# A change to a kernel

A Trainium2 kernel in raw Bass. Each change is traced through the code before it is run; then its result is given, and at the end why.

## The inputs

From the reference program:

~~~python
kernel_name = 'mk_hybrid_d1_jaxref_r8_26ca5f'
~~~

The reference program's inputs, by name, type and shape:

~~~text
L0_attn_a_x: float32 [16, 256, 128]
L0_attn_a_log_A_real: float32 [128, 64]
L0_attn_a_A_imag: float32 [128, 64]
L0_attn_a_C_re: float32 [128, 64]
L0_attn_a_C_im: float32 [128, 64]
L0_attn_a_log_dt: float32 [128]
L0_attn_a_D: float32 [128]
L0_attn_a_ln_w: float32 [128]
L0_attn_a_ln_b: float32 [128]
L0_attn_b_Wqkv: float32 [128, 384]
L0_attn_b_Wout: float32 [128, 128]
L0_ffn_gate_w: float32 [128, 8]
L0_ffn_gate_b: float32 [8]
L0_ffn_w1: float32 [8, 128, 512]
L0_ffn_b1: float32 [8, 512]
L0_ffn_w2: float32 [8, 512, 128]
L0_ffn_b2: float32 [8, 128]
L0_ffn_ws1: float32 [128, 512]
L0_ffn_bs1: float32 [512]
L0_ffn_ws2: float32 [512, 128]
L0_ffn_bs2: float32 [128]
~~~

## The kernel

This version passes the check below. Parts that the changes do not touch are left out, as marked.

~~~python
from contextlib import ExitStack
import numpy as np
import concourse.bass as bass
from concourse import mybir
ALU = mybir.AluOpType
ACT = mybir.ActivationFunctionType
AX = mybir.AxisListType
F32 = mybir.dt.float32
F16 = mybir.dt.float16
BF16 = mybir.dt.bfloat16
I32 = mybir.dt.int32
P = 128
D = 128
NB, SEQ = 16, 256
NT = NB * SEQ // P
TPB = SEQ // P
BANK = 512
EPS = 1e-5
NM = 64
LF = 16
NFFT = 2 * SEQ
NFT = NFFT // P
CB = BANK // D
NCG = NB // CB
ROUND = 12582912.0
TWO_PI_HI = 6.28125
TWO_PI_LO = 2 * np.pi - TWO_PI_HI
PI_IN = 3.1415925
NE, HID = 8, 512
NX = NE + 1
MT = HID // P
GT = BANK // P
NG = NT // GT
WS = 1024.0
UN = 8
SLOTS = 2 * NT + NE
ROW = 2 * D + 4
NH, HD = 16, 8
GH, HG = 4, 4
WQ = 64.0
LOGIT = WQ * WQ * HD ** 0.5
LOWEST = -3.0e38
ARENA = 22 * 1024 + 512
class Bag:
    pass
def norm_statistics(dve, link, stats, m):
    me, mo = stats[:, :, 1], stats[:, :, 4]
    se, so = stats[:, :, 2], stats[:, :, 5]
    dve.tensor_tensor(m.a, me, mo, ALU.add)
    dve.tensor_tensor(m.d, me, mo, ALU.subtract)
    link(dve.tensor_tensor(m.s, se, so, ALU.add))
    dve.tensor_scalar(m.mean, m.a, 0.5, None, ALU.mult)
    dve.tensor_tensor(m.q, m.d, m.d, ALU.mult)
    link(dve.tensor_scalar(m.s, m.s, 1.0 / D, EPS, ALU.mult, ALU.add))
    return dve.scalar_tensor_tensor(m.vareps, m.q, 0.25, m.s, ALU.mult, ALU.add)
def rows_of(buffer, first, last):
    m = Bag()
    m.a, m.d, m.s, m.q, m.mean, m.vareps, m.rstd, m.nmr = (buffer[:, i, first:last] for i in range(8))
    return m
def stage_semaphores(nc, ctx, prefix):
    taken = []
    def sem(name):
        taken.append(nc.alloc_semaphore(name=prefix + name))
        return taken[-1]
    def clear():
        nc.clear_and_free_semaphores(taken)
        nc.all_engine_barrier()
    ctx.callback(clear)
    return sem
def conv_stage(nc, t):
    with ExitStack() as ctx:
# ... lines 72 to 74 left out
        def carve(*shape):
            n = int(np.prod(shape))
            v = scratch[:, at[0]:at[0] + n]
            at[0] += n
            if len(shape) == 2:
                v = v.rearrange("p (a b) -> p a b", b=shape[1])
            if len(shape) == 3:
                v = v.rearrange("p (a b c) -> p a b c", b=shape[1], c=shape[2])
            return v
        FW = carve(TPB, NFFT)
        IV = carve(NFT, SEQ)
        PRM = carve(6, D)
        WLN = carve(2, D)
        OFF = carve(4)
        DCOL = carve(1)
        KEEP = carve(2)
        TMP = carve(24, D)
# ... lines 92 to 94 left out
        KCH = carve(SEQ)
        KLAG = carve(TPB, D)
        SPK = carve(4, 2, D)
        KDIG = PHR
        M4 = KQ.rearrange("p a h -> p (a h)").rearrange("p (k n) -> p k n", n=BANK)
        YS = scratch[:, mag_at:mag_at + 2 * NFT * BANK].rearrange("p (k n) -> p k n", n=BANK)
        RN = SINB.rearrange("p a h -> p (a h)").rearrange("p (k n) -> p k n", n=BANK)
        XN = t.XN
# ... lines 103 to 118 left out
        C_RE, C_IM, LAR, AIM, LDT, DT = 2, 3, 0, 1, 4, 5
        @block.sync
        def _(sp):
            sp.dma_start(PRM[:, 0:5, :], t.dram["params"].rearrange("k p h -> p k h")).then_inc(params_in, 16)
            sp.dma_start(OFF, t.dram["offsets"]).then_inc(params_in, 16)
            sp.dma_start(t.RES[:, 0:NT // 2, :], t.dram["x"].rearrange("b (t p) d -> p (b t) d", p=P)[:, 0:NT // 2, :]).then_inc(x_in, 16)
            sp.dma_start(FW, t.dram["fwd"].rearrange("t p f -> p t f")).then_inc(dct_in, 16)
            sp.dma_start(KEEP, t.dram["keep"]).then_inc(dct_in, 16)
            sp.wait_ge(empty_row, 2)
            for tag in "fg":
                sp.dma_start(t.dram["slots" + tag].rearrange("(s p) r -> p s r", p=P),
                             t.EMPTY.bitcast(I32).rearrange("p (o r) -> p o r", o=1).broadcast_to([P, SLOTS, ROW // 2])).then_inc(emptied, 16)
            sp.wait_ge(emptied, 32)
        @block.gpsimd
        def _(pool):
            def link(ins):
                link.n += 1
                ins.then_inc(pool_step, 1)
                pool.wait_ge(pool_step, link.n)
# ... lines 138 to 148 left out
            def sums(g, k):
                pool.wait_ge(prod_ready, 2 * g + k + 1)
                if g >= 2:
                    pool.wait_ge(inv_mm, 2 * (g - 1))
                ys = YS[:, NFT * (g % 2) + k, :]
                yi = YS[:, NFT * (g % 2) + 2 + k, :]
                nc.gpsimd.tensor_tensor(ys, M4[:, 0, :], M4[:, 1, :], ALU.subtract)
                nc.gpsimd.tensor_tensor(yi, M4[:, 2, :], M4[:, 3, :], ALU.add).then_inc(ys_ready, 1)
            def finish(g):
                s = slice(8 * g, 8 * g + 8)
                pool.wait_ge(r_var, g + 1)
                nc.gpsimd.tensor_tensor(m.rstd[:, s], m.vareps[:, s], t.MHALF[:, 0:8], ALU.pow).then_inc(r_rstd, 1)
                for tt in range(TPB):
                    pool.wait_ge(rn_ready, 2 * g + tt + 1)
                    rn = RN[:, 2 * (g % 2) + tt, :].rearrange("p (b h) -> p b h", h=D)
                    res = t.RES[:, 2 * CB * g + tt:2 * CB * (g + 1):2, :]
                    if g == 0 and tt == 0:
                        pool.wait_ge(ln_in, 48)
                    link(nc.gpsimd.tensor_tensor(rn, rn, WLN[:, 0:1, :].broadcast_to([P, CB, D]), ALU.mult))
# ... lines 168 to 176 left out
        def _(act):
# ... lines 178 to 208 left out
            for g in range(NCG):
                act.wait_ge(r_nmr, g + 1)
                for tt in range(TPB):
                    if g >= 2:
                        act.wait_ge(res_ready, 2 * (g - 2) + tt + 1)
# ... lines 214 to 220 left out
        def _(pe):
            def forward(g, k):
                n = 2 * g + k
                if n >= 2:
                    pe.wait_ge(prod_ready, n - 1)
                for i, ft in enumerate((k, 2 + k)):
                    for st in range(TPB):
                        ins = pe.matmul(ps[2 * (n % 2) + i], FW[:, st, P * ft:P * ft + P],
                                        XN[:, 2 * CB * g + st:2 * CB * (g + 1):2, :], start=(st == 0), stop=(st == TPB - 1))
                ins.then_inc(fwd_mm, 1)
            def inverse(g):
                pe.wait_ge(ys_ready, 2 * g + 2)
                for tt in range(TPB):
                    if g >= 1:
                        pe.wait_ge(rn_ready, 2 * (g - 1) + tt + 1)
                    for ft in range(NFT):
                        ins = pe.matmul(ps[6 + tt], IV[:, ft, P * tt:P * tt + P], YS[:, NFT * (g % 2) + ft, :],
                                        start=(ft == 0), stop=(ft == NFT - 1))
                    ins.then_inc(inv_mm, 1)
# ... lines 240 to 251 left out
            pe.wait_ge(kch_sb, 1)
            for i in range(TPB):
                ins = pe.transpose(ps[5][:, D * i:D * i + D], KCH[:, P * i:P * i + P], t.ID)
            ins.then_inc(klag_mm, 1)
            pe.wait_ge(klag_sb, 1)
            for ft in range(NFT):
                for st in range(TPB):
                    ins = pe.matmul(ps[4][:, D * ft:D * ft + D], FW[:, st, P * ft:P * ft + P], KLAG[:, st, :],
                                    start=(st == 0), stop=(st == TPB - 1))
            ins.then_inc(kf_mm, 1)
            pe.wait_ge(xn_ready, 1)
# ... lines 263 to 269 left out
        def _(dve):
            def link(ins):
                link.n += 1
                ins.then_inc(dve_step, 1)
                dve.wait_ge(dve_step, link.n)
            link.n = 0
            tt_, ts, stt = dve.tensor_tensor, dve.tensor_scalar, dve.scalar_tensor_tensor
            def turn_rest(phase, whole):
                link(ts(whole, phase, 1.0 / (2 * np.pi), ROUND, ALU.mult, ALU.add))
                link(ts(whole, whole, -ROUND, None, ALU.add))
                link(stt(phase, whole, -TWO_PI_HI, phase, ALU.mult, ALU.add))
                link(stt(phase, whole, -TWO_PI_LO, phase, ALU.mult, ALU.add))
                return ts(phase, phase, PI_IN, -PI_IN, ALU.min, ALU.max)
            EA, DTC = PRM[:, LAR, :], PRM[:, DT, :]
            AR, R1, R16, E1R, SN = (TMP[:, i, :] for i in (0, 1, 2, 3, 4))
            CS = TMP[:, 5, :]
# ... lines 286 to 305 left out
            CRE, CIM, AIMC = PRM[:, C_RE, :], PRM[:, C_IM, :], PRM[:, AIM, :]
            dve.wait_ge(mags, 1)
            dve.wait_ge(sines, 2)
            EXD = MAG2[:, 1, :]
# ... lines 310 to 352 left out
            FA, FB, FD = SPK[:, 0], SPK[:, 1], SPK[:, 2]
# ... lines 354 to 359 left out
            def wide(f):
                return f.rearrange("p (o h) -> p o h", o=1).broadcast_to([P, CB, D])
            def products(g, k):
                n = 2 * g + k
                dve.wait_ge(fwd_mm, n + 1)
                if n >= 1:
                    dve.wait_ge(ys_ready, n)
                re = ps[2 * (n % 2)].rearrange("p (b h) -> p b h", h=D)
                im = ps[2 * (n % 2) + 1].rearrange("p (b h) -> p b h", h=D)
                out = M4.rearrange("p k (b h) -> p k b h", h=D)
                tt_(out[:, 0], re, wide(FA[:, k, :]), ALU.mult)
                tt_(out[:, 1], im, wide(FB[:, k, :]), ALU.mult)
                tt_(out[:, 2], re, wide(FB[:, k, :]), ALU.mult)
                tt_(out[:, 3], im, wide(FD[:, k, :]), ALU.mult).then_inc(prod_ready, 1)
            def statistics(g):
                for tt in range(TPB):
                    dve.wait_ge(inv_mm, 2 * g + tt + 1)
                    for b in range(CB):
                        ins = dve.bn_stats(t.STATS[:, 4 * tt + b, :], ps[6 + tt][:, D * b:D * b + D])
                link(ins)
                mg = rows_of(t.NRM, NT + 8 * g, NT + 8 * g + 8)
                norm_statistics(dve, link, t.STATS[:, 0:8, :], mg).then_inc(r_var, 1)
                dve.wait_ge(r_rstd, g + 1)
                stt(mg.nmr, mg.mean, -1.0, mg.rstd, ALU.mult, ALU.mult).then_inc(r_nmr, 1)
# ... lines 384 to 389 left out
def weights_stage(nc, t):
    with ExitStack() as ctx:
        sem = stage_semaphores(nc, ctx, "w_")
        STG = t.arena[:, 0:4 * HID].rearrange("p (s n) -> p s n", n=HID)
# ... lines 394 to 403 left out
        BROW = t.arena[0:2, 4096:4096 + NE * HID]
# ... lines 405 to 407 left out
        def slot(i):
            v = STG[:, i % 4, 0:jobs[i][3]]
            return v.rearrange("p (m d) -> p m d", d=D) if len(jobs[i][1].shape) == 3 else v
        @block.sync
        def _(sp):
# ... lines 413 to 425 left out
        def _(pool):
            nc.gpsimd.memset(t.B1P, 0.0).then_inc(fixed, 1)
            nc.gpsimd.memset(t.ONES16, 1.0).then_inc(fixed, 1)
            nc.gpsimd.memset(t.BEFORE, 1.0).then_inc(fixed, 1)
            pool.wait_ge(fixed, 3)
            nc.gpsimd.affine_select(out=t.BEFORE, in_=t.BEFORE, compare_op=ALU.is_gt, fill=0.0, base=0,
                                    pattern=[[1, P]], channel_multiplier=-1).then_inc(fixed, 1)
        @block.scalar
        def _(act):
            nc.scalar.activation(t.ID16, t.ID, ACT.Copy)
            act.wait_ge(b1_in, 32)
            act.wait_ge(fixed, 1)
            nc.scalar.activation(BROW, BROW, ACT.Copy, scale=WS).then_inc(b1_scaled, 1)
            act.wait_ge(b1_scaled, 1)
            nc.scalar.activation(t.B1P[0:2], BROW.rearrange("p (e n) -> p e n", n=HID), ACT.Copy).then_inc(b1_high, 1)
            for i, job in enumerate(jobs):
                act.wait_ge(loaded[i % 4], 16 * (i // 4 + 1))
                nc.scalar.activation(job[1], slot(i), ACT.Copy, scale=job[4]).then_inc(high, 1)
        @block.vector
        def _(dve):
            dve.wait_ge(b1_high, 1)
            dve.scalar_tensor_tensor(t.B1P[0:2], t.B1P[0:2], t.LOW[0:2, 2:3], BROW.rearrange("p (e n) -> p e n", n=HID),
                                     ALU.mult, ALU.add).then_inc(b1_low, 1)
            for i, job in enumerate(jobs):
                dve.wait_ge(high, i + 1)
                dve.scalar_tensor_tensor(job[2], slot(i), job[4], job[1], ALU.mult, ALU.subtract).then_inc(low, 1)
# ... lines 452 to 459 left out
        def _(pool):
            pool.wait_ge(var, 1)
            nc.gpsimd.tensor_tensor(m.rstd, m.vareps, t.MHALF[:, 0:NT], ALU.pow).then_inc(rstd, 1)
        @block.tensor
        def _(pe):
            for g in range(NG):
                pe.wait_ge(xn, g + 1)
                if g >= 4:
                    pe.wait_ge(low, g - 3)
                for j in range(GT):
                    ins = pe.transpose(t.psum[g % 4][:, P * j:P * j + P], t.XN[:, GT * g + j, :], t.ID)
                ins.then_inc(turned, 1)
        @block.scalar
        def _(act):
            for g in range(NG):
                act.wait_ge(turned, g + 1)
                nc.scalar.activation(t.XTH[:, BANK * g:BANK * (g + 1)], t.psum[g % 4], ACT.Copy).then_inc(high, 1)
        @block.vector
        def _(dve):
            def link(ins):
                link.n += 1
                ins.then_inc(dve_step, 1)
                dve.wait_ge(dve_step, link.n)
# ... lines 483 to 497 left out
def route_stage(nc, t, tag):
    with ExitStack() as ctx:
# ... lines 500 to 506 left out
        CHOSEN = at[:, base:base + n // 2].bitcast(F16).rearrange("p (e t) -> p e t", t=NT)
        INC, POS, TEMP = (at[:, base + n * i:base + n * (i + 1)].rearrange("p (e t) -> p e t", t=NT) for i in range(1, 4))
        ONE = at[:, base + 4 * n:base + 5 * n]
        E8 = at[:, base + 5 * n:base + 5 * n + 8 * NE].rearrange("p (k e) -> p k e", e=NE)
        LASTS, COUNT, TILES, UPTO, SHIFT = (E8[:, i, :] for i in range(5))
        PK = at[:, base + 5 * n + 64:base + 5 * n + 64 + NT]
        CMP = at[0:1, base + 6 * n:base + 6 * n + SLOTS * NE].rearrange("p (s e) -> p s e", e=NE)
        EIDF = at[0:1, base + 6 * n + SLOTS * NE:base + 6 * n + SLOTS * (NE + 1)]
        ROWI, ROWF = t.ROWS.bitcast(I32), t.ROWS.bitcast(F32)
        L, EQ, V, O1, O2 = (at[:, i * n:(i + 1) * n].rearrange("p (t e) -> p t e", e=NE) for i in range(5))
        S = at[:, 5 * n:5 * n + 8 * NT].rearrange("p (k t) -> p k t", t=NT)
        M1, M2, MV, GAP, DEN = (S[:, i, :] for i in range(5))
        CT = at[0:NX, 2048:2048 + NT * P]
        block = ctx.enter_context(nc.Block())
        def wide(v):
            return v.rearrange("p (t o) -> p t o", o=1).broadcast_to([P, NT, NE])
# ... lines 523 to 547 left out
        def _(pool):
            nc.gpsimd.iota(ROWI[:, :, ROW // 2 - 2], pattern=[[P, NT]], base=0, channel_multiplier=1).then_inc(iotas, 1)
            pool.wait_ge(iotas, 1)
        @block.scalar
        def _(act):
            nc.scalar.activation(t.ROWS[:, :, 0:D], t.XN, ACT.Copy).then_inc(row_high, 1)
            act.wait_ge(gap, 1)
            nc.scalar.activation(GAP, GAP, ACT.Exp).then_inc(ratio, 1)
            for g in range(NG):
                act.wait_ge(turned, g + 1)
                nc.scalar.activation(CT[:, BANK * g:BANK * (g + 1)], t.psum[g % 2][0:NX, :], ACT.Copy).then_inc(combt, 1)
        @block.vector
        def _(dve):
            def link(ins):
                link.n += 1
                ins.then_inc(dve_step, 1)
                dve.wait_ge(dve_step, link.n)
# ... lines 565 to 567 left out
            def first_of_largest(out, logits, largest):
                link(dve.tensor_reduce(largest, logits, AX.X, ALU.max))
                link(tt(EQ, logits, wide(largest), ALU.is_equal))
                link(tt(V, EQ, rank, ALU.mult))
                link(dve.tensor_reduce(MV, V, AX.X, ALU.max))
                link(tt(out, V, wide(MV), ALU.is_equal))
# ... lines 574 to 629 left out
def shared_stage(nc, t, tag):
    with ExitStack() as ctx:
# ... lines 632 to 634 left out
        HF = t.arena[:, 0:2 * MT * BANK].rearrange("p (s m n) -> p s m n", m=MT, n=BANK)
        H16 = t.arena[:, 2 * MT * BANK:4 * MT * BANK].bitcast(F16).rearrange("p (s k m n) -> p s k m n", s=2, k=2, m=MT)
        e = NE
        BIAS = t.B1[:, e, :]
        ROWI, ROWF = t.ROWS.bitcast(I32), t.ROWS.bitcast(F32)
# ... lines 640 to 642 left out
        def _(pool):
            xs = t.dram["slots" + tag]
            for k in range(2):
                for i in range(NT):
                    nc.gpsimd.indirect_dma_start(xs, bass.IndirectOffsetOnAxis(ap=t.PLACE[:, k, i:i + 1], axis=0),
                                                 ROWI[:, i, :], None).then_inc(sent, 16)
                pool.wait_ge(sent, 16 * NT * (k + 1))
                if k == 0:
                    nc.gpsimd.iota(ROWI[:, :, ROW // 2 - 2], pattern=[[P, NT]], base=NT * P,
                                   channel_multiplier=1).then_inc(second, 1)
                    nc.gpsimd.tensor_copy(ROWF[:, :, ROW // 2 - 1], t.WEIGHT2).then_inc(second, 1)
                    pool.wait_ge(second, 2)
        @block.tensor
        def _(pe):
            def up(g):
                for m in range(MT):
                    pe.wait_ge(hidden, MT * g + m + 1)
                    ms, xs = slice(P * m, P * m + P), slice(BANK * g, BANK * (g + 1))
                    pe.matmul(t.psum[m], t.W1H[:, e, ms], t.XTH[:, xs], start=True, stop=False)
                    pe.matmul(t.psum[m], t.W1H[:, e, ms], t.XTL[:, xs], start=False, stop=False)
                    pe.matmul(t.psum[m], t.W1L[:, e, ms], t.XTH[:, xs], start=False, stop=True).then_inc(up_mm, 1)
            def down(g):
                pe.wait_ge(split, g + 3)
                pe.wait_ge(merged, g + 1)
                for j in range(GT):
                    out = t.psum[4 + g % 2][:, D * j:D * j + D]
                    for m in range(MT):
                        js = slice(P * j, P * j + P)
                        hh, hl = H16[:, g % 2, 0, m, js], H16[:, g % 2, 1, m, js]
                        pe.matmul(out, hh, t.W2H[:, e, m, :], start=(m == 0), stop=False)
                        pe.matmul(out, hh, t.W2L[:, e, m, :], start=False, stop=False)
                        ins = pe.matmul(out, hl, t.W2H[:, e, m, :], start=False, stop=(m == MT - 1))
                ins.then_inc(down_mm, 1)
# ... lines 676 to 681 left out
        def _(act):
            nc.scalar.activation(HF[0:1, 0, 0, 0:1], t.MHALF[0:1, 0:1], ACT.Gelu).then_inc(primed, 1)
            act.wait_ge(primed, 1)
            act.sem_inc(hidden, MT)
            for g in range(NG):
                act.wait_ge(split, g + 1)
                for m in range(MT):
                    act.wait_ge(up_mm, MT * g + m + 1)
                    nc.scalar.activation(HF[:, g % 2, m, :], t.psum[m], ACT.Gelu,
                                         bias=BIAS[:, m:m + 1], scale=1.0 / WS).then_inc(hidden, 1)
# ... lines 692 to 696 left out
            def split_step(g):
                s = g
                dve.wait_ge(down_mm, s + 1)
                dve.wait_ge(hidden, MT * s + 2 * MT)
                dve.tensor_copy(H16[:, g % 2, 0], HF[:, g % 2]).then_inc(high, 1)
                dve.wait_ge(high, s + 1)
                dve.tensor_tensor(H16[:, g % 2, 1], HF[:, g % 2], H16[:, g % 2, 0], ALU.subtract).then_inc(split, 1)
            def merge_step(g):
                dve.wait_ge(down_mm, g + 3)
                for j in range(GT):
                    res = t.RES[:, GT * g + j, :]
                    ins = dve.scalar_tensor_tensor(res, t.psum[4 + g % 2][:, D * j:D * j + D],
                                                   t.COMBE[:, e, GT * g + j:GT * g + j + 1], res, ALU.mult, ALU.add)
                ins.then_inc(merged, 1)
# ... lines 711 to 715 left out
def routed_stage(nc, t, tag):
    with ExitStack() as ctx:
        sem = stage_semaphores(nc, ctx, f"s{tag}_")
        at = [0]
        def carve(dt, *shape):
            n = int(np.prod(shape))
            words = n if dt == F32 else n // 2
            v = t.arena[:, at[0]:at[0] + words]
            at[0] += words
            v = v if dt == F32 else v.bitcast(dt)
            names = "abcde"[:len(shape)]
            if len(shape) > 1:
                v = v.rearrange(f"p ({' '.join(names)}) -> p {' '.join(names)}", **dict(zip(names, shape)))
            return v
        SLOT = [carve(F16, ROW) for _ in range(UN)]
        XST = [carve(F16, 2, P) for _ in range(2)]
        HF = [carve(F32, MT, P) for _ in range(2)]
        H16 = [carve(F16, 2, MT, P) for _ in range(4)]
        Y = [carve(F32, D) for _ in range(4)]
        BACK = [carve(F32, 2, NT // 4, D) for _ in range(2)]
# ... lines 736 to 742 left out
        def after(eng, s, n):
            if not (isinstance(n, int) and n <= 0):
                eng.wait_ge(s, n)
        def rounds(eng, body):
            body(0, True, False)
            with eng.Fori(1, SLOTS // UN - 1) as k:
                body(k, False, False)
            body(SLOTS // UN - 1, False, True)
        def written(k, i):
            return k * (16 * UN // 4) + 16 * (i // 4 + 1)
        @block.sync
        def _(sp):
            tiles = xs.rearrange("(s p) r -> s p r", p=P)
            def body(k, first, last):
                for i in range(UN):
                    after(sp, y_out[i % 4], written(k, i) - 16 * (UN // 4))
                    sp.dma_start(SLOT[i].bitcast(I32), tiles[k * UN + i]).then_inc(slot_in[i], 16)
# ... lines 760 to 769 left out
        def _(pool):
            def body(k, first, last):
                for i in range(UN):
                    after(pool, gated, k * UN + i)
                    after(pool, y_set, k * UN + i + 1)
                    nc.gpsimd.tensor_tensor(t.GATE[:, 0:1], t.MHALF[:, 0:1], t.MHALF[:, 0:1], ALU.add).then_inc(gated, 1)
                    target = SLOT[i].bitcast(I32)[:, ROW // 2 - 2:ROW // 2 - 1]
                    nc.gpsimd.indirect_dma_start(yo, bass.IndirectOffsetOnAxis(ap=target, axis=0), Y[i % 4], None,
                                                 bounds_check=2 * NT * P - 1, oob_is_err=False).then_inc(y_out[i % 4], 16)
            rounds(pool, body)
        @block.tensor
        def _(pe):
            def turn(k, i):
                n = k * UN + i
                after(pe, slot_in[i], 16 * k + 16)
                after(pe, xt_set, n - 1)
                for part in range(2):
                    ins = pe.transpose(ps[i % 2].bitcast(F16)[:, P * part:P * part + P],
                                       SLOT[i][:, P * part:P * part + P], t.ID16)
                ins.then_inc(turned, 1)
            def up(k, i, e):
                n = k * UN + i
                after(pe, xt_set, n + 1)
                after(pe, hidden, n - 1)
                bank = ps[2 + i % 2]
                for m in range(MT):
                    out, ms = bank[:, P * m:P * m + P], slice(P * m, P * m + P)
                    pe.matmul(out, t.B1P[:, e, ms], t.ONES16, start=True, stop=False)
                    pe.matmul(out, t.W1H[:, e, ms], XST[i % 2][:, 0], start=False, stop=False)
                    pe.matmul(out, t.W1H[:, e, ms], XST[i % 2][:, 1], start=False, stop=False)
                    ins = pe.matmul(out, t.W1L[:, e, ms], XST[i % 2][:, 0], start=False, stop=True)
                ins.then_inc(up_mm, 1)
            def down(k, i, e):
                n = k * UN + i
                after(pe, split, n + 1)
                after(pe, y_set, n - 1)
                out = ps[4 + i % 2][:, 0:D]
                for m in range(MT):
                    hh, hl = H16[i % 4][:, 0, m], H16[i % 4][:, 1, m]
                    pe.matmul(out, hh, t.W2H[:, e, m, :], start=(m == 0), stop=False)
                    pe.matmul(out, hh, t.W2L[:, e, m, :], start=False, stop=False)
                    ins = pe.matmul(out, hl, t.W2H[:, e, m, :], start=False, stop=(m == MT - 1))
                ins.then_inc(down_mm, 1)
            def expert_values(k, table):
                regs = [pe.alloc_register(f"{tag}{table}{i}_{counter()}") for i in range(UN)]
                pe.load(regs, t.EID[0:1, table, k, :])
                return [pe.snap(r, min_val=0, max_val=NE - 1) for r in regs]
            names = [0]
            def counter():
                names[0] += 1
                return names[0]
            def body(k, first, last):
                mine = expert_values(k, 0)
                late = expert_values(k, 1)
                if first:
                    turn(0, 0)
                for i in range(UN):
                    if not (last and i == UN - 1):
                        turn(k if i < UN - 1 else k + 1, (i + 1) % UN)
                    up(k, i, mine[i])
                    if not (first and i < 2):
                        down(k, i - 2, late[i])
                if last:
# ... lines 833 to 836 left out
        def _(act):
            def take(k, i):
                n = k * UN + i
                after(act, turned, n + 1)
                after(act, up_mm, n - 1)
                nc.scalar.activation(XST[i % 2], ps[i % 2].bitcast(F16)[:, 0:2 * P].rearrange("p (k n) -> p k n", n=P),
                                     ACT.Copy).then_inc(xt_set, 1)
            def body(k, first, last):
                if first:
                    take(0, 0)
                for i in range(UN):
                    n = k * UN + i
                    if not (last and i == UN - 1):
                        take(k if i < UN - 1 else k + 1, (i + 1) % UN)
                    after(act, up_mm, n + 1)
                    after(act, split, n - 1)
                    nc.scalar.activation(HF[i % 2], ps[2 + i % 2].rearrange("p (m n) -> p m n", n=P), ACT.Gelu,
                                         scale=1.0 / WS).then_inc(hidden, 1)
# ... lines 855 to 857 left out
        def _(dve):
            def weigh(k, i):
                n = k * UN + i
                after(dve, down_mm, n + 1)
                after(dve, y_out[i % 4], written(k, i) - 16)
                j = i % UN
                dve.tensor_scalar(Y[i % 4], ps[4 + i % 2][:, 0:D], SLOT[j].bitcast(F32)[:, ROW // 2 - 1:ROW // 2],
                                  None, ALU.mult).then_inc(y_set, 1)
            def body(k, first, last):
                for i in range(UN):
                    n = k * UN + i
# ... lines 869 to 872 left out
                    dve.tensor_tensor(H16[i % 4][:, 1], HF[i % 2], H16[i % 4][:, 0], ALU.subtract).then_inc(split, 1)
                    if not (first and i < 2):
                        weigh(k, i - 2)
                if last:
# ... lines 877 to 886 left out
def attention_stage(nc, t):
    with ExitStack() as ctx:
        sem = stage_semaphores(nc, ctx, "a_")
        at = [0]
        def carve(dt, *shape):
            n = int(np.prod(shape))
            words = n if dt == F32 else n // 2
            v = t.arena[:, at[0]:at[0] + words]
            at[0] += words
            v = v if dt == F32 else v.bitcast(dt)
            names = "abcde"[:len(shape)]
            if len(shape) > 1:
                v = v.rearrange(f"p ({' '.join(names)}) -> p {' '.join(names)}", **dict(zip(names, shape)))
            return v
        QPAD = [carve(F16, HG, GH, SEQ) for _ in range(2)]
        KST = [carve(F16, HG, SEQ) for _ in range(2)]
        QST = carve(F16, HG, SEQ)
        HI = carve(F16, 2, SEQ)
        V32 = [carve(F32, TPB, NH, 32) for _ in range(2)]
        PR = [carve(F32, 3, BANK) for _ in range(2)]
        OT = [carve(F32, HG, SEQ) for _ in range(2)]
        ATT = carve(F32, TPB, D)
        ATH, ATL = carve(F16, SEQ), carve(F16, SEQ)
        MX = carve(F32, 2, TPB, GH, 2)
        M16 = carve(F16, 2, TPB, GH, 2, 2)
        MROW = [carve(F16, SEQ) for _ in range(2)]
        RC = carve(F32, TPB, NH)
        IDB, MASKB, MASKT = carve(BF16, P), carve(BF16, GH, P), carve(BF16, GH, P)
        ID16 = t.ID16
        CWF, CRF = carve(F32, 2 * HG, P), carve(F32, SEQ)
        CW, CR = carve(F16, 2 * HG, P), carve(F16, SEQ)
        LOWROW = t.LOW
        XH = t.XTH.rearrange("p (b n) -> p b n", n=SEQ)
        XL = t.XTL.rearrange("p (b n) -> p b n", n=SEQ)
        RESB = t.RES.rearrange("p (b t) d -> p b (t d)", t=TPB)
# ... lines 922 to 925 left out
            "proj", "v_mm", "hi", "parts", "vset", "m_mm", "m_red", "m16", "mt_mm", "mrow_set"))
        qpad_in, mrow_in = [sem(f"qpad_in{h}") for h in range(2)], [sem(f"mrow_in{h}") for h in range(2)]
        (st_mm, exps, av_mm, ot_set, ft_mm, att, fa_mm, att_hi, att_lo, fo_mm, added) = (sem(n) for n in (
            "st_mm", "exps", "av_mm", "ot_set", "ft_mm", "att", "fa_mm", "att_hi", "att_lo", "fo_mm", "added"))
        block = ctx.enter_context(nc.Block())
        def after(eng, s, n):
            if not (isinstance(n, int) and n <= 0):
                eng.wait_ge(s, n)
        def steps(body):
            def peeled(b):
                body(b, b % 2, (0 <= b < NB, -1 <= b < NB - 1, b < NB - 2, 1 <= b))
            return peeled, lambda b, q: body(b, q, (True, True, True, True))
        def pipeline(eng, body):
            peeled, full = steps(body)
            for b in range(-2, 2):
                peeled(b)
            with eng.Fori(0, (NB - 4) // 2) as k:
                for i in range(2):
                    full(2 * k + (2 + i), i)
            for b in range(NB - 2, NB + 1):
                peeled(b)
        @block.sync
        def _(sp):
            sp.dma_start(CWF[0:3], t.dram["cw"]).then_inc(consts_in, 16)
            sp.dma_start(CRF[0:3], t.dram["cr"]).then_inc(consts_in, 16)
            sp.wait_ge(ready, 1)
            def spread_q(c, r, h):
                after(sp, parts, 8 * c + 4 * h + 4)
                for g in range(GH):
                    q = slice(32 * g, 32 * g + 32)
                    sp.dma_start(QPAD[r][q, 2 * h:2 * h + 2, g, :], QST[q, 2 * h:2 * h + 2, :]).then_inc(qpad_in[h], 16)
            def spread_m(c, r, h):
                after(sp, mrow_set, 2 * c + h + 1)
                for g in range(GH):
                    for part in range(2):
                        row, src = 32 * g + 26 + part, 4 * g + 2 * part
                        sp.dma_start(QPAD[r][row:row + 1, 2 * h:2 * h + 2, g, :],
                                     MROW[h][src:src + 2, :]).then_inc(mrow_in[h], 16)
            def body(b, q, stages):
                second, first, projections, output = stages
                if second:
                    spread_m(b, q, 1)
                if projections:
                    spread_q(b + 2, q, 0)
                if first:
                    spread_m(b + 1, 1 - q, 0)
                if projections:
                    spread_q(b + 2, q, 1)
            pipeline(sp, body)
        @block.gpsimd
        def _(pool):
            for v in (QPAD[0], QPAD[1], V32[0], V32[1], IDB, MASKB, MASKT):
                nc.gpsimd.memset(v, 0.0).then_inc(cleared, 1)
            pool.wait_ge(cleared, 7)
            for v in V32:
                nc.gpsimd.memset(v[:, :, :, 8:9], 1.0).then_inc(masks, 1)
            nc.gpsimd.affine_select(out=IDB, in_=IDB, compare_op=ALU.not_equal, fill=1.0, base=0,
                                    pattern=[[-1, P]], channel_multiplier=1).then_inc(masks, 1)
            nc.gpsimd.affine_select(out=MASKB, in_=MASKB, compare_op=ALU.is_ge, fill=-1.0e30, base=0,
                                    pattern=[[0, GH], [-1, P]], channel_multiplier=1).then_inc(masks, 1)
            nc.gpsimd.affine_select(out=MASKT, in_=MASKT, compare_op=ALU.is_ge, fill=-1.0e30, base=0,
                                    pattern=[[0, GH], [1, P]], channel_multiplier=-1).then_inc(masks, 1)
        @block.tensor
        def _(pe):
            def project(c, G):
                for k in range(2):
                    out = ps[0][:, SEQ * k:SEQ * k + SEQ]
                    for i, (w, x) in enumerate(((t.QKWH, XH), (t.QKWH, XL), (t.QKWL, XH))):
                        pe.matmul(out, w[:, HG * k + G, :], x[:, c, :], start=(i == 0), stop=False)
                    ins = pe.matmul(out, CW[0:3, HG * k + G, :], CR[0:3, :], start=False, stop=True)
                ins.then_inc(proj, 1)
            def values(c):
                for tile in range(TPB):
                    js = slice(P * tile, P * tile + P)
                    for i, (x, w) in enumerate(((XH, t.VOWH), (XL, t.VOWH), (XH, t.VOWL))):
                        ins = pe.matmul(ps[0][:, js], x[:, c, js], w[:, 0:D], start=(i == 0), stop=(i == 2))
                ins.then_inc(v_mm, 1)
            def maxima(c, r, G):
                if G % 2 == 0:
                    after(pe, qpad_in[G // 2], 64 * c + 64)
                for k in range(3):
                    n = 3 * G + k
                    bank = ps[2 + n % 2]
                    after(pe, m_red, 12 * c + n - 1)
                    if k == 0:
                        pe.matmul(bank, IDB, MASKB.rearrange("p g n -> p (g n)"), start=True, stop=False)
                        for g in range(GH):
                            ins = pe.matmul(bank[:, P * g:P * g + P], QPAD[r][:, G, g, 0:P], KST[r][:, G, 0:P],
                                            start=False, stop=(g == GH - 1))
                    else:
                        out = bank.rearrange("p (h t n) -> p h t n", t=TPB, n=P)
                        pe.matmul(out[:, :, 1, :], IDB, MASKB[:, 0:2, :], start=True, stop=False, skip_group_check=True)
                        for h in range(2):
                            g = 2 * (k - 1) + h
                            for tile in range(TPB):
                                ins = pe.matmul(out[:, h, tile, :], QPAD[r][:, G, g, P:2 * P],
                                                KST[r][:, G, P * tile:P * tile + P], start=False,
                                                stop=(h == 1 and tile == 1), skip_group_check=True)
                    ins.then_inc(m_mm, 1)
            def turn_maxima(c, h):
                after(pe, m16, 2 * c + h + 1)
                for tile in range(TPB):
                    ins = pe.transpose(ps[0].bitcast(F16)[0:16, P * tile:P * tile + P],
                                       M16[:, h, tile].rearrange("p g c h -> p (g c h)"), ID16)
                ins.then_inc(mt_mm, 1)
            def scores(b, q, G):
                if G % 2 == 0:
                    after(pe, mrow_in[G // 2], 128 * b + 128)
                after(pe, exps, 4 * b + G)
                for a in range(2):
                    out = ps[5 + a].rearrange("p (h t n) -> p h t n", t=TPB, n=P)
                    pe.matmul(out[:, :, 0, :], IDB, MASKT[:, 0:2, :], start=True, stop=False, skip_group_check=True)
                    pe.matmul(ps[5 + a], KST[q][:, G, 0:P], QPAD[q][:, G, 2 * a:2 * a + 2, :], start=False, stop=True,
                              skip_group_check=True)
                pe.matmul(ps[7], IDB, MASKT.rearrange("p g n -> p (g n)"), start=True, stop=False)
                pe.matmul(ps[7], KST[q][:, G, P:2 * P], QPAD[q][:, G, :, P:2 * P], start=False, stop=True).then_inc(st_mm, 1)
            def weigh(b, q, G):
                after(pe, exps, 4 * b + G + 1)
                if G == 0:
                    after(pe, vset, b + 1)
                if G % 2 == 0:
                    after(pe, ot_set, 2 * b - 1 + G // 2)
                half = ps[4][:, SEQ * (G % 2):SEQ * (G % 2) + SEQ]
                for g in range(GH):
                    out = half[32 * g:32 * g + 32, :]
                    early = PR[G % 2][:, g // 2, SEQ * (g % 2):SEQ * (g % 2) + SEQ]
                    late = PR[G % 2][:, 2, P * g:P * g + P]
                    pe.matmul(out, V32[q][:, 0, 4 * G + g, :], early, start=True, stop=False)
                    ins = pe.matmul(out[:, P:2 * P], V32[q][:, 1, 4 * G + g, :], late, start=False, stop=True)
                ins.then_inc(av_mm, 1)
            def turn_back(b, q, tile):
                if tile == 0:
                    after(pe, ot_set, 2 * b + 2)
                    after(pe, added, b)
                else:
                    after(pe, att, 2 * b + 1)
                for G in range(HG):
                    ins = pe.transpose(ps[1][:, P * G:P * G + P], OT[q][:, G, P * tile:P * tile + P], t.ID)
                ins.then_inc(ft_mm, 1)
            def turn_out(b):
                after(pe, att, 2 * b + 2)
                for tile in range(TPB):
                    ins = pe.transpose(ps[1][:, P * tile:P * tile + P], ATT[:, tile, :], t.ID)
                ins.then_inc(fa_mm, 1)
            def project_out(b):
                after(pe, att_lo, b + 1)
                for tile in range(TPB):
                    js, out = slice(P * tile, P * tile + P), slice(SEQ + P * tile, SEQ + P * tile + P)
                    for i, (x, w) in enumerate(((ATH, t.VOWH), (ATL, t.VOWH), (ATH, t.VOWL))):
                        ins = pe.matmul(ps[1][:, out], x[:, js], w[:, D:2 * D], start=(i == 0), stop=(i == 2))
                ins.then_inc(fo_mm, 1)
            def body(b, q, stages):
                second, first, projections, output = stages
                for G in range(HG):
                    if second:
                        scores(b, q, G)
                    if first:
                        maxima(b + 1, 1 - q, G)
                    if output:
                        if G < TPB:
                            turn_back(b - 1, 1 - q, G)
                        elif G == 2:
                            turn_out(b - 1)
                        else:
                            project_out(b - 1)
                    if G == 0 and second:
                        after(pe, vset, b + 1)
                        turn_maxima(b, 1)
                    if G == 2 and first:
                        if projections:
                            after(pe, parts, 8 * b + 20)
                        turn_maxima(b + 1, 0)
                    if projections:
                        if G % 2 == 0:
                            after(pe, mrow_set, 2 * b + 2 + G // 2)
                        after(pe, parts, 8 * b + 16 + 2 * G)
                        project(b + 2, G)
                    if second:
                        weigh(b, q, G)
                    if first and G == HG - 1:
                        if projections:
                            after(pe, parts, 8 * b + 24)
                        after(pe, mrow_set, 2 * b + 3)
                        values(b + 1)
            pe.wait_ge(cast, 2)
            pe.wait_ge(masks, 5)
            pipeline(pe, body)
        @block.scalar
        def _(act):
            act.wait_ge(consts_in, 32)
            nc.scalar.activation(CW[0:3], CWF[0:3], ACT.Copy).then_inc(cast, 1)
            nc.scalar.activation(CR[0:3], CRF[0:3], ACT.Copy).then_inc(cast, 1)
            nc.scalar.activation(RC[0:1, 0, 0:1], t.MHALF[0:1, 0:1], ACT.Exp).then_inc(cast, 1)
            act.wait_ge(cast, 3)
            act.wait_ge(masks, 2)
            act.sem_inc(ready, 1)
            def highs(c, G):
                after(act, proj, 4 * c + G + 1)
                nc.scalar.activation(HI, ps[0].rearrange("p (k n) -> p k n", n=SEQ), ACT.Copy).then_inc(hi, 1)
            def values(c, r):
                after(act, v_mm, c + 1)
                nc.scalar.activation(V32[r][:, :, :, 0:8], ps[0][:, 0:SEQ].rearrange("p (t h d) -> p t h d", t=TPB, d=8),
                                     ACT.Copy).then_inc(vset, 1)
            def maxima_rows(c, h):
                after(act, mt_mm, 2 * c + h + 1)
                after(act, mrow_in[h], 128 * c)
                nc.scalar.activation(MROW[h][0:16, :], ps[0].bitcast(F16)[0:16, 0:SEQ], ACT.Copy).then_inc(mrow_set, 1)
            def expo(b, G):
                after(act, st_mm, 4 * b + G + 1)
                after(act, av_mm, 4 * b + G - 1)
                nc.scalar.activation(PR[G % 2], t.psum_all[:, 5:8, :], ACT.Exp, scale=1.0 / LOGIT).then_inc(exps, 1)
            def take_out(b, q, half):
                after(act, av_mm, 4 * b + 2 * half + 2)
                nc.scalar.activation(OT[q][:, 2 * half:2 * half + 2, :], ps[4].rearrange("p (g n) -> p g n", n=SEQ),
                                     ACT.Copy).then_inc(ot_set, 1)
            def out_high(b):
                after(act, fa_mm, b + 1)
                nc.scalar.activation(ATH, ps[1][:, 0:SEQ], ACT.Copy).then_inc(att_hi, 1)
            def body(b, q, stages):
                second, first, projections, output = stages
                for G in range(HG):
                    if second:
                        expo(b, G)
                    if output and G == 2:
                        out_high(b - 1)
                    if G == 0 and second:
                        maxima_rows(b, 1)
                    if G == 2 and first:
                        maxima_rows(b + 1, 0)
                    if projections:
                        highs(b + 2, G)
                    if second and G % 2 == 1:
                        take_out(b, q, G // 2)
                if first:
                    values(b + 1, 1 - q)
            pipeline(act, body)
        @block.vector
        def _(dve):
            tt, ts, stt = dve.tensor_tensor, dve.tensor_scalar, dve.scalar_tensor_tensor
            def split(c, r, G):
                after(dve, hi, 4 * c + G + 1)
                if G % 2 == 0:
                    after(dve, qpad_in[G // 2], 64 * c)
                after(dve, st_mm, 4 * c + G - 7)
                for k, out in enumerate((QST, KST[r])):
                    stt(out[:, G, :], HI[:, k, :], LOWROW[:, k:k + 1], ps[0][:, SEQ * k:SEQ * k + SEQ],
                        ALU.mult, ALU.add).then_inc(parts, 1)
            def reduce(c, G):
                for k in range(3):
                    n = 3 * G + k
                    after(dve, m_mm, 12 * c + n + 1)
                    if k == 0:
                        out, src = MX[:, G // 2, 0, :, G % 2], ps[2 + n % 2].rearrange("p (g n) -> p g n", n=P)
                    else:
                        out, src = MX[:, G // 2, 1, 2 * (k - 1):2 * k, G % 2], ps[2 + n % 2].rearrange("p (g n) -> p g n", n=SEQ)
                    dve.tensor_reduce(out, src, AX.X, ALU.max).then_inc(m_red, 1)
            def split_maxima(c, h):
                after(dve, m_red, 12 * c + 6 * h + 6)
                after(dve, mt_mm, 2 * c + h - 1)
                mx = MX[:, h].rearrange("p t g h -> p (t g) h")
                hi_m, lo_m = (M16[:, h, :, :, i, :].rearrange("p t g h -> p (t g) h") for i in range(2))
                ts(hi_m, mx, -1.0 / 1024, None, ALU.mult).then_inc(m_high, 1)
                after(dve, m_high, 2 * c + h + 1)
                stt(lo_m, mx, -1.0 / 1024, hi_m, ALU.mult, ALU.subtract).then_inc(m16, 1)
            def normalise(b, tile):
                after(dve, ft_mm, 2 * b + tile + 1)
                src = ps[1].rearrange("p (h d) -> p h d", d=32)
                dve.reciprocal(RC[:, tile, :], src[:, :, 8]).then_inc(rc_set, 1)
                dve.wait_ge(rc_set, 2 * b + tile + 1)
                tt(ATT[:, tile, :].rearrange("p (h d) -> p h d", d=8), src[:, :, 0:8],
                   RC[:, tile, :].rearrange("p (h o) -> p h o", o=1).broadcast_to([P, NH, 8]), ALU.mult).then_inc(att, 1)
            def out_low(b):
                after(dve, att_hi, b + 1)
                tt(ATL, ps[1][:, 0:SEQ], ATH, ALU.subtract).then_inc(att_lo, 1)
            def add(b):
                after(dve, fo_mm, b + 1)
                stt(RESB[:, b, :], ps[1][:, SEQ:2 * SEQ], 1.0 / (WQ * WQ), RESB[:, b, :], ALU.mult, ALU.add).then_inc(added, 1)
            def body(b, q, stages):
                second, first, projections, output = stages
                for G in range(HG):
                    if first:
                        reduce(b + 1, G)
                        if G % 2 == 1:
                            split_maxima(b + 1, G // 2)
                    if output:
                        if G < TPB:
                            normalise(b - 1, G)
                        elif G == 2:
                            out_low(b - 1)
                        else:
                            add(b - 1)
                    if projections:
                        split(b + 2, q, G)
            pipeline(dve, body)
def host_tables():
    c = {}
    s = np.arange(SEQ)
    f = np.arange(SEQ)
    ang = 2 * np.pi * np.outer(s, f) / NFFT
    fwd = np.concatenate([np.cos(ang), -np.sin(ang)], 1)
    fwd[:, SEQ] = (-1.0) ** s
    inv = np.concatenate([2 * np.cos(ang.T), -2 * np.sin(ang.T)], 0) / NFFT
    inv[0] = 1.0 / NFFT
    inv[SEQ] = (-1.0) ** s / NFFT
    c["fwd"] = fwd.reshape(TPB, P, NFFT)
    c["inv"] = inv.reshape(NFT, P, SEQ)
    off = np.zeros((P, 4))
    off[:NM] = [np.pi / 2, np.pi / 2, np.pi, 0]
    off[NM:] = [np.pi, 0, np.pi / 2, 0]
# ... lines 1235 to 1239 left out
    c["rank"] = np.tile(np.arange(NE, 0, -1.0), (P, 1))
# ... lines 1241 to 1258 left out
def build(nc, dram):
    with ExitStack() as ctx:
        t = Bag()
        t.dram = dram
        def sb(name, shape, dt=F32):
            return ctx.enter_context(nc.sbuf_tensor(name, shape, dt))
# ... lines 1265 to 1270 left out
        t.psum_all = ctx.enter_context(nc.psum_tensor("banks", [P, 8, BANK], F32))[:]
# ... lines 1272 to 1305 left out
def write_out(nc, t):
    with nc.semaphore("stored") as stored, nc.Block() as block:
        @block.sync
        def _(sp):
            sp.dma_start(t.dram["out"].rearrange("b (t p) d -> p (b t) d", p=P), t.RES).then_inc(stored, 16)
            sp.wait_ge(stored, 16)
def kernel(**inputs):
    import concourse.bacc as bacc
    from concourse.bass_utils import run_bass_kernel_spmd
    def of(name):
        return np.asarray(inputs["L0_" + name])
    def both(a):
        return np.concatenate([a.T, a.T], 0)
# ... lines 1319 to 1338 left out
    dram = {k: nc.dram_tensor("in_" + k, v.shape, F32, kind="ExternalInput").ap() for k, v in arrays.items()}
    for tag in "fg":
        dram["slots" + tag] = nc.dram_tensor("slots_" + tag, (SLOTS * P, ROW // 2), I32).ap()
        dram["expert_out" + tag] = nc.dram_tensor("expert_out_" + tag, (2 * NT * P, D), F32).ap()
    dram["out"] = nc.dram_tensor("out_x", (NB, SEQ, D), F32, kind="ExternalOutput").ap()
# ... lines 1344 to 1347 left out
~~~

## The check

Each version is built for the chip and then run in the instruction-level simulator with its race detector on. The run must end, and the outputs must be finite and agree with the reference within bounds. A version can fail by a data race, a semaphore race, a deadlock, NaN or inf, wrong values, a read of memory that it has not written, or a refusal by the build. The simulator fills memory that was never written with NaN and refuses most reads of bytes that still belong to an earlier tile. The race detector takes semaphore waits and drains, with what follows from them, as order. Queue order serves between TensorE's matmuls and transposes, except in the row-tile case below; on another engine it does not order a compute instruction's write after an earlier compute instruction's read, whatever the distance. It also counts as data races, when nothing orders them, two engines on one PSUM bank and 32-partition quadrant, reads included; two matmuls from different row tiles of one tiling mode into one bank and quadrant; and two Pool instructions in which different Q7 cores both read or both write the same 16 partitions, the cores being counted from each operand's start partition. A wait on an engine's compute instruction covers its earlier compute instructions. Most reads of SBUF or PSUM bytes last written under another tensor's name are refused, padding included.

## Change 1, to the kernel above

~~~diff
--- before.py
+++ after.py
@@ -1000,10 +1000,10 @@
                     for i, (x, w) in enumerate(((XH, t.VOWH), (XL, t.VOWH), (XH, t.VOWL))):
                         ins = pe.matmul(ps[0][:, js], x[:, c, js], w[:, 0:D], start=(i == 0), stop=(i == 2))
                 ins.then_inc(v_mm, 1)
-            def maxima(c, r, G):
-                if G % 2 == 0:
+            def maxima(c, r, G, blocks):
+                if G % 2 == 0 and 0 in blocks:
                     after(pe, qpad_in[G // 2], 64 * c + 64)
-                for k in range(3):
+                for k in blocks:
                     n = 3 * G + k
                     bank = ps[2 + n % 2]
                     after(pe, m_red, 12 * c + n - 1)
@@ -1080,14 +1080,7 @@
                     if second:
                         scores(b, q, G)
                     if first:
-                        maxima(b + 1, 1 - q, G)
-                    if output:
-                        if G < TPB:
-                            turn_back(b - 1, 1 - q, G)
-                        elif G == 2:
-                            turn_out(b - 1)
-                        else:
-                            project_out(b - 1)
+                        maxima(b + 1, 1 - q, G, (0, 1))
                     if G == 0 and second:
                         after(pe, vset, b + 1)
                         turn_maxima(b, 1)
@@ -1100,6 +1093,15 @@
                             after(pe, mrow_set, 2 * b + 2 + G // 2)
                         after(pe, parts, 8 * b + 16 + 2 * G)
                         project(b + 2, G)
+                    if first:
+                        maxima(b + 1, 1 - q, G, (2,))
+                    if output:
+                        if G < TPB:
+                            turn_back(b - 1, 1 - q, G)
+                        elif G == 2:
+                            turn_out(b - 1)
+                        else:
+                            project_out(b - 1)
                     if second:
                         weigh(b, q, G)
                     if first and G == HG - 1:
~~~

### Trace

1. Hunks in order.
 - `maxima` gains `blocks`. It touches banks `ps[2]`/`ps[3]` and semaphores `qpad_in`, `m_red`, `m_mm`. The qpad wait is kept only where block 0 is issued.
 - In the PE body, blocks (0, 1) stay after `scores`. The output branch (`turn_back`, `turn_out`, `project_out`; bank `ps[1]`; `ft_mm`, `fa_mm`, `fo_mm`) leaves that place.
 - After `project(b + 2, G)`, block (2,) and then the output branch are issued, before `weigh`.
 - ACT, DVE and SP streams are unchanged.

2. Block numbering. For one G, n = 3G, 3G+1, 3G+2 are still issued in that order. `after(pe, m_red, 12 * c + n - 1)` still frees the bank used two blocks earlier, and `m_mm` still counts 12c+n+1. Only `ps[0]` and `ps[1]` work comes between. For G=3, c=2: block 2 has n=11 on `ps[3]` and waits m_red 34, which covers n=9. The bank turn-over holds.

3. Does the later block 2 read `QPAD` or `KST` after a rewrite? `spread_m(b+1, ., 0)` needs mrow_set 2b+3, so m16 2b+3, so m_red 12(b+1)+6, which is after all blocks of G=0 and 1. The h=1 half needs m_red 12(b+1)+12 in the same way. Rewrites for c=b+3 pass `after(dve, st_mm, 4 * c + G - 7)`, meaning scores(b+1, G) completed. Those matmuls follow the block on PE, and TensorE matmuls complete in program order according to the Trainium skill on the tensor engine. `QPAD` spreads follow `parts`. No overwrite is found.

4. Do block 2 and the projection now wait on each other through DVE? At G, `project(b+2, G)` waits parts 8b+16+2G, the splits of G-1. DVE issues those before `reduce(b+1, G)`. With b=1, G=1: parts 26 comes from split(3,0), which follows normalise(0,0), needing ft_mm 1 from turn_back(0,0), issued at G=0. That chain closes.

5. Early trips. For b=-2, -1 and 0, `output` is false because `1 <= b` fails, so the moved branch issues nothing. At b=-1, G=2, ACT runs maxima_rows(0,0), giving mrow_set 1. At b=0 it runs maxima_rows(0,1) giving 2 and maxima_rows(1,0) giving 3. PE project(2,2) at b=0 waits 2·0+2+1 = 3, and ACT has no `out_high` in the way. These trips advance.

6. Trip b=1, G=0 and G=1, the first with output.
 - PE G=0: maxima(2,0) blocks 0 and 1, turn_maxima(1,1) on m16 4 (set in trip 0), project(3,0) on mrow_set 4. ACT reaches maxima_rows(1,1) after expo(1,0), giving 4. Then block 2, turn_back(0,0), weigh(1,0).
 - PE G=1: project(3,1), block 2, turn_back(0,1) on att 1, weigh(1,1). ACT take_out(1,.,0) needs av_mm 6, which weigh(1,1) gives.
 Both iterations complete.

7. Trip b=1, G=2 on PE. scores(1,2) needs exps 6 and mrow_in[1] 256, from spread_m(1,1) after mrow_set 4. Maxima blocks 0 and 1 follow. turn_maxima(2,0) waits parts 28 (split(3,1)) and m16 5 (split_maxima(2,0)), both on DVE's G=1 pass; mt_mm becomes 5. Next comes `after(pe, mrow_set, 2 * b + 2 + G // 2)` = 5 before project(3,2). PE stops there until mrow_set is 5.

8. Who makes mrow_set 5? Only ACT's `maxima_rows(b + 1, 0)` = maxima_rows(2,0). ACT's G=2 order is `expo(b, G)`, then `if output and G == 2: out_high(b - 1)`, then `maxima_rows`. out_high(0) executes `after(act, fa_mm, b + 1)` = fa_mm 1. The sole producer is `turn_out(0)`, ending `ins.then_inc(fa_mm, 1)`. In the changed body turn_out(0) stands after project(3,2) and block 2.

9. Can another increment break the cycle? fa_mm is 0, as no earlier trip has output. mrow_set stands at 4, with no other increment in the printed attention code. PE waits mrow_set 5 → ACT maxima_rows(2,0), queued behind out_high(0) → fa_mm 1 → PE turn_out(0), queued behind PE's wait. The cycle closes on one pair of queues whatever the timing. In the old order turn_out(0) preceded turn_maxima and project, so fa_mm came first.

10. Remaining engines. DVE would stop in reduce(2,2) at m_mm for n=8, since block 2 is behind the same wait. `project_out` at G=3 is never reached. The left-out semaphore list and other stages lie outside the cycle.

11. Weighing: the bank turn-over and operand lifetimes stand, and no race is found before b=1, G=2. The certain fault is the PE/ACT cycle between mrow_set 5 and fa_mm 1, in the peeled trip b=1. The forecast is a hang.

Verdict before the run: it deadlocks (chance of passing: 2 in 100).

### Result

The version deadlocked.

~~~text
DeadlockException: Deadlock detected!
simulate(): machine quiescent with 8 timeline(s) still parked — deadlock:
  Core 0: PE waits for ACT, ACT waits for PE.
  The program has branches, so an instruction said to be still to come may never run.
  Core 0: PE is stuck at I-6911 (EventSemaphore, just before kernel.py:994): a_mrow_set (Sem116) is 4 and must be >= 5. ACT I-8007 (Activation, kernel.py:1134) would add 1, but comes 2 instructions after I-8004, where ACT is stuck; 7 more instructions would add to it.
  Core 0: ACT is stuck at I-8004 (Activation, kernel.py:1145): a_fa_mm (Sem127) is 0 and must be >= 1. PE I-6928 (Matmult, kernel.py:1068) would add 1, but comes 15 instructions after I-6911, where PE is stuck; 5 more instructions would add to it.
  Core 0: PL is stuck at I-8756 (EventSemaphore, just before kernel.py:66): barrier_Pool_Activation_PE_DVE_SP_gather (Sem96) is 0 and must be >= 4. PE I-8749 (Drain, just after kernel.py:1075) would add 1, but comes 756 instructions after I-6911, where PE is stuck; 43 more instructions would add to it.
  Core 0: SP is stuck at I-6266 (DMACopy, kernel.py:962): a_mrow_set (Sem116) is 4 and must be >= 5. ACT I-8007 (Activation, kernel.py:1134) would add 1, but comes 2 instructions after I-8004, where ACT is stuck; 7 more instructions would add to it.
  Core 0: DVE is stuck at I-8368 (TensorReduce, kernel.py:1183): a_m_mm (Sem112) is 32 and must be >= 33. PE I-6925 (Matmult, kernel.py:1021) would add 1, but comes 13 instr
~~~

## Trying a fix

Steps 8 and 9 found this fault: PE I-6911 holds `a_mrow_set` at 4 of 5, and ACT I-8004 holds `a_fa_mm` at 0 of 1. ACT must take `maxima_rows` and `highs` before `out_high`, matching PE's new order, which stays. The message's DVE line is cut.

~~~diff
--- before.py
+++ after.py
@@ -1149,6 +1149,4 @@
                     if second:
                         expo(b, G)
-                    if output and G == 2:
-                        out_high(b - 1)
                     if G == 0 and second:
                         maxima_rows(b, 1)
@@ -1157,4 +1155,6 @@
                     if projections:
                         highs(b + 2, G)
+                    if output and G == 2:
+                        out_high(b - 1)
                     if second and G % 2 == 1:
                         take_out(b, q, G // 2)
~~~

`maxima_rows(2,0)` raises `mrow_set` to 5, PE runs `project(3,2)`, block 2 and `turn_out(0)`, then `out_high(0)` proceeds. The new risk is a cycle through DVE: `project(3,3)` waits for `split(3,2)`, behind `out_low(0)`, which needs `att_hi`; its `fa_mm` comes from PE's G=2 pass, so that closes. `ps[1]` and `ATH` keep their `fa_mm`, `att_hi` and `att_lo` waits, and counts are unchanged. A pass is likely. Chance of passing: 93 in 100.

The patched version passed the check.

The passing run confirms the repair: the cycle is gone and no second fault showed, though the patched version was not run on a chip. It cures the fault, and the change's PE order stays whole. The instruction named at each stop is the one that waits: ACT, stuck at I-8004, keeps `a_mrow_set` at 4, and PE, stuck at I-6911, keeps `a_fa_mm` at 0. "ACT must take `maxima_rows` and `highs` before `out_high`" asks too much: only `maxima_rows` has to go first. The patch gives up issuing `out_high` ahead of either; the order with `out_high` between `maxima_rows` and `highs` was not run.

## Why change 1 failed

Each engine passes its waits in program order, so two queues deadlock when each holds, behind a wait, the increment that the other awaits. The rule comes from the code and the message.



A chip would hang too (not run); the Trainium skill on debugging hangs names unsatisfiable semaphore waits as a cause.

The trace in hindsight. The forecast of a hang was right and for the real cause; steps 7 to 9 decided it. Step 10's stop in `reduce(2,2)` also agrees with the message: 12·2 + 8 + 1 = 33.

Step 2 is inexact where it says "Only `ps[0]` and `ps[1]` work comes between". Between blocks 1 and 2 of one G stands `ps[0]` work alone; the `ps[1]` work now follows block 2. The bank conclusion is unaffected.

The left-out lines carried no part of the verdict. The patched version's pass supports steps 2 and 3, that the later block 2 causes no race in the simulator; it settles nothing about a chip.

To carry over. When a block that increments a semaphore moves later on one engine's queue, list the waits it now stands behind, and for each find the producing instruction and what its own queue waits on first, following the chain until it ends or comes back to the moved block. Do this for every pattern of guards under which the moved block runs, beginning with the first such trip.
